# A change to a kernel

A Trainium2 kernel in raw Bass. Each change is traced through the code before it is run; then its result is given, and at the end why.

## The kernel

This version passes the check below. Parts that the changes do not touch are left out, as marked.

~~~python
from contextlib import ExitStack
import concourse.bass as bass
from concourse import mybir
ALU = mybir.AluOpType
ACT = mybir.ActivationFunctionType
AX = mybir.AxisListType.X
F32 = mybir.dt.float32
F32R = mybir.dt.float32r
BF16 = mybir.dt.bfloat16
I32 = mybir.dt.int32
U32 = mybir.dt.uint32
P = 128
BANK = 512
XS_RING = 10
# ... lines 15 to 22 left out
def build(nc, x, x_t, ctx_t, wk, wv, wq_t, wo, bo, w_router, w_expert, w_shared_in, w_shared_out, out):
    B, N, D = x.shape
    KD = D // P
    INNER = wk.shape[2]
    PAIRS = INNER // P
    M = ctx_t.shape[2] // B
    H = 2 * PAIRS
    HM = H * M
    HALF = HM // 2
    HH = H // 2
    KEYS = [min(P, HM - c) for c in range(0, HM, P)]
    KC = len(KEYS)
    SCALE = float(INNER // H) ** -0.5
    TB = N // P
    T = B * TB
    E = w_expert.shape[0]
    EW = w_expert.shape[2]
    NR = w_router.shape[1]
    SJ = w_shared_out.shape[0] // P
    SHID = SJ * P
    G4 = 4
    GT = G4 * P
    SG = 2
    ST = SG * P
    NG = T // SG
    NG_FIRST = 5
    TG = T // G4
# ... lines 50 to 65 stand in the diff
            return ctx.enter_context(nc.sbuf_tensor(name, shape, dt))
        def psum(name, shape):
# ... lines 68 to 73 left out
        with ExitStack() as early:
# ... lines 75 to 84 left out
            ws_raw = early_sb("ws_raw", [P, KD * 2 * SHID + SJ * D])
            g_low = early_sb("g_low", [P, B, KD, HM], F32R)
            filler = early_sb("filler", [P, D])
        low = sb("low", [P, KD * T * P + SJ * D], F32R)
        hs = sb("hs", [P, 2, 2, SJ, ST], F32R)
# ... lines 90 to 98 stand in the diff
        stats = sb("stats", [P, T, 6])
        moments1 = sb("moments1", [P, T, 2])
# ... lines 101 to 114 left out
        srec = sb("srec", [P, 2, H])
        probs = sb("probs", [P, 2, HM])
# ... lines 117 to 123 stand in the diff
        oh = sb("oh", [P, 2, R8, E])
        slot = sb("slot", [P, R8, E])
        slots = sb("slots", [P, 2, R8, E])
        top1 = sb("top1", [P, R8])
        top2 = sb("top2", [P, R8])
        pick = sb("pick", [P, R8])
        picked = sb("picked", [P, T, E], BF16)
        picked_before = sb("picked_before", [P, E], BF16)
        earlier = sb("earlier", [P, P], BF16)
# ... lines 133 to 139 left out
        counts = sb("counts", [1, E])
# ... lines 141 to 157 left out
        quad = psum("quad", [P, 2, 2, BANK])
        turned = psum("turned", [P, 2, BANK])
# ... lines 160 to 165 stand in the diff
        x2t_low = low[:, 0:KD * T * P].rearrange("p (k c) -> p k c", k=KD)
        wso_low = low[:, KD * T * P:].rearrange("p (j d) -> p j d", j=SJ)
        x2t, wr, wsi, wso = (x2t_high, x2t_low), (wr_high, wr_low), (wsi_high, wsi_low), (wso_high, wso_low)
# ... lines 169 to 172 left out
        for c in range(0, NI + SJ * D, SPLIT):
# ... lines 174 to 177 left out
        ws_slices.insert(0, tuple(w[:, :, :].rearrange("p k n -> p (k n)") for w in (wr_sb, wr_high, wr_low)))
# ... lines 179 to 197 left out
        names = """kv_w_in wv_in wq_in wo_in bo_in wr_in ws_in we_in rows_filled filler_set blocks_cleared
            ident_cleared ident_set kt_in_ps kt_set vt_in_ps vt_set g_in_ps g_high_set g_set vo_in_ps vo_set bo_set
            dve_link pool_link consts_set
# ... lines 201 to 208 stand in the diff
        S = {n: sem(n) for n in names}
        x_in = [sem(f"x_in{c}") for c in range(T // G4)]
        scattered = [[sem(f"scattered{g}_{c}") for c in range(2)] for g in range(TG)]
        xt_in = [sem(f"xt_in{c}") for c in range(TG)]
        xs_in = [sem(f"xs_in{c}") for c in range(XS_RING)]
        ys_sent = [sem(f"ys_sent{c}") for c in range(YS_RING)]
        results_in = [[sem(f"{c}_in{q}") for c in ("first", "second")] for q in range(T // G4)]
        def g_ps(n):
            return quad[:, min(n, 1), :, :] if n < 2 * KD - 1 else result[:, :, :]
        def vt_ps(j):
            return (turned if j < 2 else result)[:, j % 2, 0:B * M]
        def vo_ps(n):
            return (turned[:, 0, 0:D], turned[:, 1, 0:D], result[:, 0, 0:D])[n % 3]
        def shared_bank(n):
            m, last = n - NG_FIRST * SJ, (ET - 1) % 2
            if m < 0:
                return quad[:, n % 4 // 2, n % 2, :]
            return (turned[:, 1 - last, :], turned[:, last, :], quad[:, 0, 1 - last, :], quad[:, 0, last, :],
                    quad[:, 1, last, :], quad[:, 1, 1 - last, :])[m % 6]
        def out_bank(t):
            return turned[:, t % 2, :] if t >= T - SG else result[:, t % 2, :]
# ... lines 230 to 234 left out
        def _(sp):
            sp.dma_start(wk_sb[:, :, :], wk).then_inc(S["kv_w_in"], 16)
            sp.dma_start(wqt_sb[:, :, :], wq_t).then_inc(S["wq_in"], 16)
            sp.dma_start(wv_sb[:, :, :], wv).then_inc(S["wv_in"], 16)
            def load_xt(c):
                sp.dma_start(rows0[:, c * G4:(c + 1) * G4, 0:D], x_t[:, c * G4:(c + 1) * G4, :]).then_inc(xt_in[c], 16)
            load_xt(0)
            sp.dma_start(wo_sb[:, :, :], wo).then_inc(S["wo_in"], 16)
            sp.wait_ge(S["bo_cleared"], 1)
            sp.dma_start(bo_rows[0:M, :], bo.unsqueeze(0).to_broadcast([M, D])).then_inc(S["bo_in"], 16)
            for c in range(1, T // G4):
# ... lines 246 to 252 stand in the diff
            const_rows = xs_dram[CONST0:, :].rearrange("(n p) d -> p n d", p=P)
            sp.dma_start(const_rows[:, :, 0:D], filler[:, :].unsqueeze(1).to_broadcast([P, CONST_BLOCKS, D])).then_inc(S["rows_filled"], 16)
            sp.dma_start(const_rows[:, :, D:XW], spare[:, :, :]).then_inc(S["rows_filled"], 16)
            sp.wait_ge(S["pads_known"], 1)
            for e0 in range(0, E, 4):
                rows_after = [sp.value_load(pad_row[0:1, e:e + 1], min_val=0, max_val=CONST0) for e in range(e0, e0 + 4)]
                for e, row in zip(range(e0, e0 + 4), rows_after):
                    block_row = CONST0 + (E - 1 + e) * P
                    sp.dma_start(xs_dram[bass.ds(row, P), :], xs_dram[block_row:block_row + P, :]).then_inc(S["padded"], 16)
            def row_of(t):
                return sp.value_load(tile_row[0:1, t:t + 1], min_val=0, max_val=CONST0 + (E - 2) * P)
            def load(t, row):
                sp.dma_start(xs[:, t % XS_RING, :], xs_dram[bass.ds(row, P), :]).then_inc(xs_in[t % XS_RING], 16)
            sp.wait_ge(S["experts_set"], 2)
            ahead = [row_of(t) for t in range(4)]
            for g in range(TG):
                for c in range(2):
                    sp.wait_ge(scattered[g][c], 16 * G4)
            sp.wait_ge(S["padded"], 16 * E)
            for t in range(ET):
                if t >= XS_RING:
                    sp.wait_ge(S["xst_in_ps"], t - XS_RING + 1)
                    sp.wait_ge(S["kept"], t - XS_RING + 1)
# ... lines 276 to 278 left out
            for slot in range(YS_RING):
                sp.wait_ge(ys_sent[slot], 16 * len(range(slot, ET, YS_RING)))
            for q in range(T // G4):
                for c, buf in enumerate((first, second)):
                    sp.dma_start(buf[:, q * G4:(q + 1) * G4, :],
# ... lines 284 to 286 left out
            for q in range(TG - 1):
                sp.wait_ge(S["combined"], q + 1)
                b, tb = q * G4 // TB, q * G4 % TB
                sp.dma_start(out_rows[:, b, tb:tb + G4, :], x_all[:, q * G4:(q + 1) * G4, :]).then_inc(S["out_stored"], 16)
            sp.wait_ge(S["combined"], TG)
            last_stores = ((T - 4, 2), (T - 2, 1), (T - 1, 1))
            for t, size in last_stores:
                sp.wait_ge(S["shared_added"], t + size)
                b, tb = t // TB, t % TB
                sp.dma_start(out_rows[:, b, tb:tb + size, :], x_all[:, t:t + size, :]).then_inc(S["out_stored"], 16)
            sp.wait_ge(S["out_stored"], 16 * (TG - 1 + len(last_stores)))
        @block.gpsimd
        def _(pool):
# ... lines 300 to 306 left out
            pool.memset(ident[:, :], 0.0).then_inc(S["ident_cleared"], 1)
            pool.memset(bo_rows[:, :], 0.0).then_inc(S["bo_cleared"], 1)
            pool.memset(filler[:, :], 0.0).then_inc(S["filler_set"], 1)
            linked(pool.memset(spare[:, :, :], 0.0))
            pool.iota(spare[:, :, 0].bitcast(I32), pattern=[[P, CONST_BLOCKS]], base=2 * T * P, channel_multiplier=1).then_inc(S["filler_set"], 1)
# ... lines 312 to 317 stand in the diff
            linked(pool.iota(rows0[:, :, D].bitcast(I32), pattern=[[1, T]], base=0, channel_multiplier=T))
            linked(pool.iota(rank_first[:, :], pattern=[[-1, E]], base=E, channel_multiplier=0,
# ... lines 320 to 339 left out
            def rstd(t):
                pool.wait_ge(S["var2_set"], t + 1)
                pool.tensor_tensor(rstd2[:, t:t + 1], var2[:, t:t + 1], exponent[:, :], ALU.pow).then_inc(S["rstd2_set"], 1)
                pool.wait_ge(S["rstd2_set"], t + 1)
                pool.tensor_tensor(offset2[:, t:t + 1], minus_mean[:, t:t + 1], rstd2[:, t:t + 1],
                                   ALU.mult).then_inc(S["offset2_set"], 1)
# ... lines 346 to 370 left out
            def stamp_first(r):
                batch = slice(r * R8, (r + 1) * R8)
                pool.wait_ge(S["weights_set"], 2 * (r + 1))
                pool.tensor_copy(rows0[:, batch, D + 1], w12[:, 0, batch]).then_inc(S["stamped"], 1)
                pool.wait_ge(S["pos_set"], r + 1)
                pool.wait_ge(S["stamped"], 5 * r + 1)
            def stamp_second(g):
                group = slice(g * G4, (g + 1) * G4)
                pool.wait_ge(scattered[g][0], 16 * G4)
                pool.iota(rows0[:, group, D].bitcast(I32), pattern=[[1, G4]], base=T * P + g * G4,
                          channel_multiplier=T).then_inc(S["stamped"], 1)
                pool.tensor_copy(rows0[:, group, D + 1], w12[:, 1, group]).then_inc(S["stamped"], 1)
                r, h = g * G4 // R8, g % (R8 // G4)
                pool.wait_ge(S["stamped"], 5 * r + 1 + 2 * (h + 1))
            def scatter(g, c, part=range(G4)):
                for t in range(g * G4 + part[0], g * G4 + part[-1] + 1):
                    pool.indirect_dma_start(xs_dram, bass.IndirectOffsetOnAxis(pos[:, c, t:t + 1], 0),
                                            rows0[:, t, :], None).then_inc(scattered[g][c], 16)
            def step(t):
                if t + 4 < T:
# ... lines 391 to 402 stand in the diff
                    rstd_first(2 + t // G4, 2 * G4 + t - 1, 2 * G4 + t + 3)
# ... lines 404 to 412 stand in the diff
            scatter(1, 1)
            stamp_first(1)
            scatter(2, 0)
            scatter(3, 0)
            stamp_second(2)
            scatter(2, 1)
            stamp_second(3)
            scatter(3, 1)
# ... lines 421 to 425 left out
        def _(pe):
            mm, transpose = nc.tensor.matmul, nc.tensor.transpose
            def kv_t(w, ps_of, ready):
                for j in range(PAIRS):
                    for k in range(KD):
                        last = mm(ps_of(j), w[:, k, j * P:(j + 1) * P], ctx_sb[:, k, :],
                                  start=(k == 0), stop=(k == KD - 1))
                    last.then_inc(ready, 1)
            def fold_q(n):
# ... lines 435 to 439 left out
                for j in range(PAIRS):
                    c = (j % 2) * 2 * M
                    last = mm(g_ps(n)[:, j // 2, c:c + 2 * M], wqt_sb[:, j, k * P:(k + 1) * P],
                              kt_sb[:, j, b, :, :].rearrange("p a m -> p (a m)"), start=True, stop=True)
                last.then_inc(S["g_in_ps"], 1)
            def fold_o(b, slices=range(KC)):
                for c in slices:
# ... lines 447 to 452 left out
                    for j in pairs:
                        last = mm(vo_ps(n)[0:KEYS[c], :], vt_sb[:, j, b, c * P:c * P + KEYS[c]], wo_sb[:, j, :],
                                  start=(j == pairs[0]), stop=(j == pairs[-1]))
                    last.then_inc(S["vo_in_ps"], 1)
            def scores(t):
# ... lines 458 to 460 left out
                for half in range(2):
                    for k in range(KD):
                        for a, b in PASSES:
                            last = mm(quad[:, t % 2, half, 0:HALF], xt[a][:, t % 2, k, :],
                                      gk[b][:, t // TB, k, half * HALF:(half + 1) * HALF],
                                      start=(k == 0 and (a, b) == PASSES[0]), stop=(k == KD - 1 and (a, b) == PASSES[-1]))
                last.then_inc(S["scores_in_ps"], 1)
            def turn_probs(t):
                pe.wait_ge(S["probs_set"], t + 1)
                if t >= 1:
                    pe.wait_ge(S["pt_set"], t)
                for c in range(KC):
                    last = transpose(turned_flat[0:KEYS[c], c * P:(c + 1) * P], probs[:, t % 2, c * P:c * P + KEYS[c]], ident[:, :])
                last.then_inc(S["pt_in_ps"], 1)
            def attend(t):
                pe.wait_ge(S["pt_set"], t + 1)
                if t >= 1:
                    pe.wait_ge(S["x2_set"], t)
                for c in range(KC):
                    last = mm(result_x, pt_sb[0:KEYS[c], c, :], vo_sb[0:KEYS[c], t // TB, c, :],
                              start=(c == 0), stop=(c == KC - 1))
                last.then_inc(S["attn_in_ps"], 1)
            def turn_xn2(t):
                pe.wait_ge(S["xn2_set"], t + 1)
                if t >= 1:
                    pe.wait_ge(S["x2t_low_set"], t)
                for k in range(KD):
                    last = transpose(result[:, 1, k * P:(k + 1) * P], rows0[:, t, k * P:(k + 1) * P], ident[:, :])
                last.then_inc(S["xn2t_in_ps"], 1)
            pe.wait_ge(S["warm_set"], 1)
            for n in range(WARM):
                mm(result[:, 1, 0:P], warm_sb[:, :], warm_sb[:, :], start=True, stop=True)
            pe.wait_ge(S["kv_w_in"], 32)
            kv_t(wk_sb, lambda j: quad[:, j // 2, j % 2, 0:B * M], S["kt_in_ps"])
# ... lines 495 to 511 left out
            pe.wait_ge(S["g_set"], B * KD)
            fold_o(1)
# ... lines 514 to 529 stand in the diff
                if r >= 1:
                    pe.wait_ge(S["before_set"], r)
                out3 = at.rearrange("p (t e) -> p t e", e=E)
                mm(at, earlier[:, :], picked[:, r * R8:(r + 1) * R8, :].rearrange("p t e -> p (t e)"), start=True, stop=False)
                if r >= 1:
                    mm(out3, ones[:, :], picked_before[:, :].unsqueeze(1).to_broadcast([P, R8, E]), start=False, stop=False)
                for n in range(R8 - 1):
                    later = R8 - 1 - n
                    last = mm(out3[:, n + 1:, :], ones[:, :], picked[:, r * R8 + n, :].unsqueeze(1).to_broadcast([P, later, E]),
                              start=False, stop=(n == R8 - 2))
                last.then_inc(S["ranks_in_ps"], 1)
            def count(at):
                r = TR - 1
                pe.wait_ge(S["picked_set"], r + 1)
                pe.wait_ge(S["before_set"], r)
# ... lines 545 to 563 stand in the diff
                    shared_in(0, (0,))
                if t == T - 2:
# ... lines 566 to 582 stand in the diff
                for j in slices:
                    n = g * SJ + j
                    m, last_tile = n - NG_FIRST * SJ, ET - 1
                    if 4 <= n and m < 0:
                        pe.wait_ge(S["hp_set"], n - 3)
                    if 0 <= m < 2:
                        pe.wait_ge(S["xst_set"], last_tile + m)
                    if 2 <= m < 4:
                        pe.wait_ge(S["eh_set"], last_tile + m - 2)
                    if 4 <= m < 6:
                        pe.wait_ge(S["eht_set"], ET)
                    if 6 <= m:
                        pe.wait_ge(S["hp_set"], n - 5)
                    for half in range(2):
                        c = half * SHID + j * P
                        for k in range(KD):
                            for a, b in PASSES:
                                last = mm(shared_bank(n)[:, half * ST:(half + 1) * ST], wsi[a][:, k, c:c + P],
                                          x2t[b][:, k, g * ST:(g + 1) * ST],
                                          start=(k == 0 and (a, b) == PASSES[0]), stop=(k == KD - 1 and (a, b) == PASSES[-1]))
                    last.then_inc(S["shared_in_ps"], 1)
            def shared_out(g):
                pe.wait_ge(S["hs_set"], (g + 1) * SJ)
                for t in range(SG):
                    n = g * SG + t
                    if 2 <= n < T - SG:
                        pe.wait_ge(S["shared_added"], n - 1)
                    for j in range(SJ):
                        for a, b in PASSES:
                            last = mm(out_bank(n)[:, 0:D], hs[:, g % 2, a, j, t * P:(t + 1) * P], wso[b][:, j, :],
                                      start=(j == 0 and (a, b) == PASSES[0]), stop=(j == SJ - 1 and (a, b) == PASSES[-1]))
# ... lines 614 to 638 stand in the diff
            def weights_at(t):
                return pe.value_load(expert_off[0:1, t:t + 1], min_val=0, max_val=(E - 1) * EW)
            def turn_xs(t):
                pe.wait_ge(xs_in[t % XS_RING], (t // XS_RING + 1) * 16)
                for k in range(KD):
                    last = transpose(turned[:, t % 2, k * P:(k + 1) * P], xs[:, t % XS_RING, k * P:(k + 1) * P], ident[:, :])
                last.then_inc(S["xst_in_ps"], 1)
            def expert_in(t, off):
                pe.wait_ge(S["xst_set"], t + 1)
                for k in range(KD):
                    last = mm(quad[:, 0, t % 2, 0:2 * P], xst[:, t % 2, k, :], we_flat[:, bass.ds(off + k * 2 * P, 2 * P)],
                              start=(k == 0), stop=(k == KD - 1))
                last.then_inc(S["gu_in_ps"], 1)
            def turn_h(t):
                pe.wait_ge(S["eh_set"], t + 1)
                transpose(quad[:, 1, t % 2, 0:P], eh[:, t % 2, :], ident[:, :]).then_inc(S["eht_in_ps"], 1)
            def expert_out(t, off):
# ... lines 656 to 658 left out
                mm(result[:, t % 2, 0:D], eht[:, t % 2, :], we_flat[:, bass.ds(off + KD * 2 * P, D)],
                   start=True, stop=True).then_inc(S["y_in_ps"], 1)
            pe.wait_ge(S["experts_set"], 2)
# ... lines 662 to 668 left out
            pe.wait_ge(S["shared_added"], NG_FIRST * SG)
            for t in range(ET):
# ... lines 671 to 677 left out
                if t >= ET - 2:
                    shared_in(NG_FIRST, (t - ET + 2,))
# ... lines 680 to 687 left out
        def _(act):
            copy = nc.scalar.copy
# ... lines 690 to 706 left out
            def xt_out(t):
# ... lines 708 to 711 left out
                copy(xt_high[:, t % 2, :, :].rearrange("p k c -> p (k c)"), rows0[:, t, 0:D]).then_inc(S["xt_high_set"], 1)
            def vo_out(n):
                act.wait_ge(S["vo_in_ps"], n + 1)
                b, c = n // KC, n % KC
                copy(vo_sb[0:KEYS[c], b, c, :], vo_ps(n)[0:KEYS[c], :]).then_inc(S["vo_set"], 1)
# ... lines 717 to 739 left out
            def pt_out(t):
                act.wait_ge(S["pt_in_ps"], t + 1)
                copy(pt_sb[:, 0:KC - 1, :].rearrange("p c k -> p (c k)"), turned[:, 0, :])
                copy(pt_sb[0:KEYS[-1], KC - 1, :], turned[0:KEYS[-1], 1, 0:P]).then_inc(S["pt_set"], 1)
            def xn2t_out(t):
                act.wait_ge(S["xn2t_in_ps"], t + 1)
                copy(x2t_high[:, :, bass.ds(t * P, P)],
                     result[:, 1, 0:KD * P].rearrange("p (k c) -> p k c", k=KD)).then_inc(S["xn2t_set"], 1)
            def apply2(t):
# ... lines 749 to 759 stand in the diff
                                     scale=0.5).then_inc(S["side_set"], 1)
            def load_expert_weights(n):
                if n == 0:
                    act.wait_ge(S["scores_in_ps"], T)
                    act.wait_ge(S["ws_split"], len(ws_slices))
                    act.wait_ge(S["rows_filled"], 32)
                share = slice(n * (E // WE_PARTS), (n + 1) * (E // WE_PARTS))
                act.dma_start(we_sb[:, share, :], w_expert.rearrange("e p n -> p e n")[:, share, :]).then_inc(S["we_in"], 16)
            def step(t):
                pt_out(t)
                if t + 2 < T:
# ... lines 771 to 787 stand in the diff
                    for n in SPLITS[t]:
                        split_high(n)
            def split_high(n):
                raw, high, _ = ws_slices[n]
                if n == 0:
# ... lines 793 to 800 stand in the diff
                    act.wait_ge(S["hp_set"], n - 1)
                nc.scalar.activation(sg[:, n % 2, :], shared_bank(n)[:, 0:ST], ACT.Silu).then_inc(S["silu_set"], 1)
            def hs_high(n):
                g, j = n // SJ, n % SJ
                act.wait_ge(S["hp_set"], n + 1)
                if g >= 2:
                    act.wait_ge(S["down_in_ps"], (g - 1) * SG)
                copy(hs[:, g % 2, HIGH, j, :], hp[:, n % 2, :]).then_inc(S["hs_high_set"], 1)
# ... lines 809 to 830 stand in the diff
                act.wait_ge(S["xst_in_ps"], t + 1)
                if t >= 2:
                    act.wait_ge(S["gu_in_ps"], t - 1)
                copy(xst[:, t % 2, :, :].rearrange("p k c -> p (k c)"), turned[:, t % 2, 0:D]).then_inc(S["xst_set"], 1)
            def expert_silu(t):
# ... lines 836 to 838 left out
                nc.scalar.activation(esg[:, t % 2, :], quad[:, 0, t % 2, 0:P], ACT.Silu).then_inc(S["esg_set"], 1)
            def y_out(t):
# ... lines 841 to 844 left out
                nc.scalar.activation(ys[:, t % YS_RING, :], result[:, t % 2, 0:D], ACT.Copy,
# ... lines 846 to 851 left out
            for t in range(ET):
# ... lines 853 to 857 left out
                if t == ET - 2:
                    shared_silu(NG_FIRST * SJ)
            for n in range(NG_FIRST * SJ + 1, NG * SJ):
                shared_next(n)
            hs_high(NG * SJ - 1)
        @block.vector
        def _(dve):
# ... lines 865 to 875 left out
            for j in range(PAIRS):
                dve.wait_ge(S["kt_in_ps"], j + 1)
                for a in range(2):
                    q = slice(a * P // 2, (a + 1) * P // 2)
                    v.tensor_copy(kt_sb[q, j, :, a, :],
                                  quad[q, j // 2, j % 2, 0:B * M].rearrange("p (b m) -> p b m", b=B)).then_inc(S["kt_set"], 1)
# ... lines 882 to 950 left out
            def residual(t):
                dve.wait_ge(S["attn_in_ps"], t + 1)
                v.tensor_tensor(x_all[:, t, :], result_x, x_all[:, t, :], ALU.add).then_inc(S["x2_set"], 1)
            def norm2_stats(t):
                dve.wait_ge(S["x2_set"], t + 1)
                v.bn_stats(stats2[:, :], x_all[:, t, :]).then_inc(S["stats2_set"], 1)
# ... lines 957 to 963 left out
            def x2t_rest(t):
                dve.wait_ge(S["xn2t_set"], t + 1)
# ... lines 966 to 975 stand in the diff
                return slice(r * R8, (r + 1) * R8)
            def best_of(l, top):
                linked(v.tensor_reduce(top, l, AX, ALU.max))
                linked(v.tensor_tensor(eq[:, :, :], l, te(top), ALU.is_equal))
                marked(v.tensor_tensor(eq[:, :, :], eq[:, :, :], rank_first[:, :].unsqueeze(1).to_broadcast([P, R8, E]), ALU.mult))
            def first_of_best(c):
                wait_marked()
                linked(v.tensor_reduce(pick[:, :], eq[:, :, :], AX, ALU.max))
                linked(v.tensor_tensor(oh[:, c, :, :], eq[:, :, :], te(pick[:, :]), ALU.is_equal))
# ... lines 985 to 991 stand in the diff
                marked(v.scalar_tensor_tensor(lg2[:, :, :], oh[:, 0, :, :], MASKED, lg[:, batch(r), 0:E], ALU.mult, ALU.add))
# ... lines 993 to 995 left out
            def choose_second(r):
                first_of_best(1)
                v.tensor_tensor(picked[:, batch(r), :], oh[:, 0, :, :], oh[:, 1, :, :], ALU.add).then_inc(S["picked_set"], 1)
                v.tensor_tensor(gap[:, batch(r)], top2[:, :], top1[:, :], ALU.subtract).then_inc(S["gaps_set"], 1)
            def count_before(r):
                dve.wait_ge(S["picked_set"], r + 1)
                with nc.allow_low_precision(reason="counts up to 16 are exact in bfloat16"):
                    v.tensor_reduce(picked_before[:, :], picked[:, batch(r), :].rearrange("p t e -> p e t"), AX,
                                    ALU.add).then_inc(S["before_set"], 1)
            def weights(r):
                dve.wait_ge(S["side_set"], r + 1)
                v.tensor_scalar(w12[:, 0, batch(r)], side[:, batch(r)], -0.5, 0.5, ALU.mult, ALU.add).then_inc(S["weights_set"], 1)
                v.tensor_scalar(w12[:, 1, batch(r)], side[:, batch(r)], 0.5, 0.5, ALU.mult, ALU.add).then_inc(S["weights_set"], 1)
            def add_regions(r, at):
                dve.wait_ge(S["ranks_in_ps"], r + 1)
                v.tensor_tensor(slot[:, :, :], at.rearrange("p (t e) -> p t e", e=E),
                                region_row[:, :].unsqueeze(1).to_broadcast([P, R8, E]), ALU.add).then_inc(S["ranked"], 1)
            def positions(r):
                dve.wait_ge(S["ranked"], r + 1)
# ... lines 1015 to 1042 stand in the diff
                    sums(t + 2)
                if second:
# ... lines 1045 to 1056 stand in the diff
                    norm1_var(2 * G4 + t - 1, 2 * G4 + t + 3, norm1_stats(2 * G4 + t + 1, 2 * G4 + t + 3))
            def hs_product(n):
                dve.wait_ge(S["silu_set"], n + 1)
                if n >= 2:
                    dve.wait_ge(S["hs_high_set"], n - 1)
                    dve.wait_ge(S["hs_set"], n - 1)
                v.tensor_tensor(hp[:, n % 2, :], sg[:, n % 2, :], shared_bank(n)[:, ST:2 * ST],
                                ALU.mult).then_inc(S["hp_set"], 1)
            def hs_rest(n):
                g, j = n // SJ, n % SJ
# ... lines 1067 to 1071 left out
            def shared_h(n):
                hs_product(n)
                hs_rest(n - 1)
            def add_shared(t):
                dve.wait_ge(S["down_in_ps"], t + 1)
                v.scalar_tensor_tensor(x_all[:, t, :], out_bank(t)[:, 0:D], sgate[:, t:t + 1],
# ... lines 1078 to 1108 stand in the diff
            marked(v.tensor_tensor(steps[:, :, 0:T], counts[:, :].unsqueeze(2).to_broadcast([1, E, T]),
                                   step_rows[:, :].unsqueeze(1).to_broadcast([1, E, T]), ALU.is_gt))
            shared_h(9)
# ... lines 1112 to 1115 left out
            shared_h(10)
            wait_marked()
            linked(v.tensor_reduce(tiles_until[:, :], steps[:, :, :], AX, ALU.add))
            shared_h(11)
# ... lines 1120 to 1123 left out
            shared_h(12)
            wait_marked()
            marked(v.tensor_reduce(ewf[:, :], past[:, :, :], AX, ALU.add))
            shared_h(13)
            wait_marked()
            marked(v.tensor_tensor(past[:, :, :], past[:, :, :], skip[:, :].unsqueeze(1).to_broadcast([1, ET, E]), ALU.mult))
            shared_h(14)
            wait_marked()
            linked(v.tensor_scalar(ewf[:, :], ewf[:, :], float(E - 1), float(EW), ALU.min, ALU.mult))
            v.tensor_copy(expert_off[:, :], ewf[:, :]).then_inc(S["experts_set"], 1)
            marked(v.tensor_reduce(rowf[:, :], past[:, :, :], AX, ALU.add))
            shared_h(15)
            wait_marked()
            v.tensor_tensor(tile_row[:, :], rowf[:, :], tile_first[:, :], ALU.add).then_inc(S["experts_set"], 1)
            add_shared(4)
            add_shared(5)
            for g in range(4, NG_FIRST):
                for n in range(g * SJ, (g + 1) * SJ):
                    shared_h(n)
                for t in range((g - 1) * SG, g * SG):
                    add_shared(t)
            hs_rest(NG_FIRST * SJ - 1)
            for t in range((NG_FIRST - 1) * SG, NG_FIRST * SG):
# ... lines 1147 to 1150 left out
            def expert_h(t):
# ... lines 1152 to 1154 left out
                v.tensor_tensor(eh[:, t % 2, :], esg[:, t % 2, :], quad[:, 0, t % 2, P:2 * P], ALU.mult).then_inc(S["eh_set"], 1)
            def eht_out(t):
# ... lines 1157 to 1159 left out
                v.tensor_copy(eht[:, t % 2, :], quad[:, 1, t % 2, 0:P]).then_inc(S["eht_set"], 1)
# ... lines 1161 to 1171 left out
            def add_choices(q):
# ... lines 1173 to 1179 left out
                v.tensor_tensor(x_all[:, group, :], x_all[:, group, :], second[:, group, :], ALU.add).then_inc(S["combined"], 1)
# ... lines 1181 to 1197 left out
            dve.wait_ge(S["combined"], TG)
            for t in range(T - 4, T):
                add_shared(t)
def kernel(**inputs):
# ... lines 1202 to 1206 left out
    B, N, D = x.shape
    M = c.shape[1]
    gate, up, down = a["L0_ffn_We_gate"], a["L0_ffn_We_up"], a["L0_ffn_We_down"]
    E, HID, _ = gate.shape
    KD = D // P
# ... lines 1212 to 1239 left out
~~~

## The check

Each version is built for the chip and then run in the instruction-level simulator with its race detector on. The run must end, and the outputs must be finite and agree with the reference within bounds. A version can fail by a data race, a semaphore race, a deadlock, NaN or inf, wrong values, a read of memory that it has not written, or a refusal by the build. The simulator fills memory that was never written with NaN and refuses most reads of bytes that still belong to an earlier tile.

## Change 1, to the kernel above

~~~diff
--- before.py
+++ after.py
@@ -50,16 +50,14 @@
     R8 = 8
     TR = T // R8
     ET = 2 * T + E - 1
-    SCORE_W = NR + 1
     XW = D + 4
     REGION = T * P + P
     CONST0 = E * REGION
     CONST_BLOCKS = 2 * E - 1
     xs_dram = nc.dram_tensor("tokens_by_expert", (CONST0 + CONST_BLOCKS * P, XW), F32, kind="Internal").ap()
     results_dram = nc.dram_tensor("results", ((2 * T + CONST_BLOCKS) * P, D), F32, kind="Internal").ap()
-    LOGITS_AT = (6, 10)
-    TURNED_AT = (7, 11)
-    RANKS_AT = T - 2
+    ROUTE_AT = R8 + 2
+    LOGIT_W = 18
     WARM = 56
     with ExitStack() as ctx:
         def sb(name, shape, dt=F32):
@@ -90,9 +88,9 @@
         wsi_low = sb("wsi_low", [P, KD, 2 * SHID], F32R)
         expert_bufs = sb("expert_bufs", [P, B * KD * HM + B * KC * D])
         we_sb = sb("we_sb", [P, E, EW])
-        wr_sb = sb("wr_sb", [P, KD, NR])
-        wr_high = sb("wr_high", [P, KD, NR], F32R)
-        wr_low = sb("wr_low", [P, KD, NR], F32R)
+        wr_sb = sb("wr_sb", [P, KD, LOGIT_W])
+        wr_high = sb("wr_high", [P, KD, LOGIT_W], F32R)
+        wr_low = sb("wr_low", [P, KD, LOGIT_W], F32R)
         wsi_high = sb("wsi_high", [P, KD, 2 * SHID], F32R)
         wso_high = sb("wso_high", [P, SJ, D], F32R)
         ident = sb("ident", [P, P])
@@ -117,7 +115,6 @@
         pt_sb = sb("pt_sb", [P, KC, P])
         sg = sb("sg", [P, 2, ST])
         hp = sb("hp", [P, 2, ST])
-        lt_sb = sb("lt", [NR, GT])
         lg = sb("lg", [P, T, NR])
         lg2 = sb("lg2", [P, R8, E])
         eq = sb("eq", [P, R8, E])
@@ -160,6 +157,9 @@
         result = psum("result", [P, 2, BANK])
         turned_flat = turned[:, :, :].rearrange("p a n -> p (a n)")
         result_x = result[:, 0, 0:D]
+        logits_ps = result[:, 1, D:D + R8 * LOGIT_W].rearrange("p (t n) -> p t n", t=R8)
+        ranks_ps = (quad[:, 1, 1, 0:R8 * E], turned[:, 1, P:P + R8 * E])
+        counts_ps = turned[:, 1, 3 * P:3 * P + E]
         vt_sb = vt_all[:, :].rearrange("p (j b c) -> p j b c", j=PAIRS, b=B)
         we_flat = we_sb[:, :, :].rearrange("p e n -> p (e n)")
         second = we_flat[:, 0:T * D].rearrange("p (t d) -> p t d", t=T)
@@ -201,8 +201,8 @@
             var1_set rstd1_set wq_mean_set wq_set xt_high_set xt_set scores_in_ps max_found shifted exps_set summed recip_set probs_set
             pt_in_ps pt_set attn_in_ps x2_set stats2_set moments2_set var2_set rstd2_set offset2_set
             xn2_set xn2t_in_ps xn2t_set
-            lt_in_ps lt_set logits_in_ps lg_set picked_set before_set ranks_in_ps ranked gaps_set side_set weights_set
-            pos_set tgate_set counted pads_known padded experts_set stamped bo_cleared
+            logits_in_ps lg_set picked_set before_set ranks_in_ps ranked gaps_set side_set weights_set
+            pos_set tgate_set counted pads_known padded experts_set stamped bo_cleared wr_cleared
             ws_high_set ws_split x2t_low_set shared_in_ps silu_set hp_set hs_high_set hs_set down_in_ps shared_added
             xst_in_ps xst_set gu_in_ps esg_set eh_set eht_in_ps eht_set y_in_ps ys_set kept
             first_added combined out_stored warm_set""".split()
@@ -246,7 +246,8 @@
                 b, tb = c * G4 // TB, c * G4 % TB
                 sp.dma_start(x_all[:, c * G4:(c + 1) * G4, :], rows(x)[:, b, tb:tb + G4, :]).then_inc(x_in[c], 16)
                 load_xt(c)
-            sp.dma_start(wr_sb[:, :, :], w_router.rearrange("(k p) n -> p k n", p=P)).then_inc(S["wr_in"], 16)
+            sp.wait_ge(S["wr_cleared"], 1)
+            sp.dma_start(wr_sb[:, :, 0:NR], w_router.rearrange("(k p) n -> p k n", p=P)).then_inc(S["wr_in"], 16)
             sp.dma_start(ws_raw[:, 0:NI].rearrange("p (k n) -> p k n", k=KD), w_shared_in.rearrange("(k p) n -> p k n", p=P)).then_inc(S["ws_in"], 16)
             sp.dma_start(ws_raw[:, NI:].rearrange("p (j n) -> p j n", j=SJ), w_shared_out.rearrange("(j p) n -> p j n", p=P)).then_inc(S["ws_in"], 16)
             sp.wait_ge(S["filler_set"], 2)
@@ -312,6 +313,7 @@
             pool.wait_ge(S["ident_cleared"], 1)
             pool.affine_select(out=ident[:, :], in_=ident[:, :], compare_op=ALU.not_equal, fill=1.0, base=0,
                                pattern=[[-1, P]], channel_multiplier=1).then_inc(S["ident_set"], 1)
+            pool.memset(wr_sb[:, :, :], 0.0).then_inc(S["wr_cleared"], 1)
             pool.memset(vt_all[:, :], 0.0).then_inc(S["blocks_cleared"], 1)
             linked(pool.memset(exponent[:, :], RSQRT))
             linked(pool.memset(rows0[:, :, D:XW], 0.0))
@@ -391,12 +393,6 @@
                     xt_rest(t + 4)
                 if t + 2 < T:
                     normalize(t + 2, t % 2)
-                if t == T - 1:
-                    pool.wait_ge(S["rows_filled"], 32)
-                    stamp_first(0)
-                    scatter(0, 0, range(0, 3))
-                if t == T:
-                    scatter(0, 0, range(3, G4))
                 if 1 <= t:
                     rstd(t - 1)
                 if t in (1, 5):
@@ -404,9 +400,18 @@
                 if t < SPLIT_STEPS:
                     for n in SPLITS[t]:
                         split_low(n)
-            for t in range(T + 1):
+            for t in range(T - 2):
                 step(t)
-            scatter(1, 0)
+            pool.wait_ge(S["rows_filled"], 32)
+            stamp_first(0)
+            scatter(0, 0, range(0, 2))
+            rstd(T - 3)
+            scatter(0, 0, range(2, G4))
+            scatter(1, 0, range(0, 1))
+            rstd(T - 2)
+            scatter(1, 0, range(1, 3))
+            rstd(T - 1)
+            scatter(1, 0, range(3, G4))
             stamp_second(0)
             scatter(0, 1)
             stamp_second(1)
@@ -514,16 +519,12 @@
             scores(2)
             pe.wait_ge(S["vo_set"], B * (KC - 1))
             pe.wait_ge(S["bo_set"], B)
-            def logits(g, bank):
+            def logits(t):
+                pe.wait_ge(S["x2t_low_set"], t + 1)
                 for k in range(KD):
                     for a, b in PASSES:
-                        last = mm(bank[0:NR, :], wr[a][:, k, :], x2t[b][:, k, g * GT:(g + 1) * GT],
+                        last = mm(logits_ps[:, t % R8, :], x2t[a][:, k, t * P:(t + 1) * P], wr[b][:, k, :],
                                   start=(k == 0 and (a, b) == PASSES[0]), stop=(k == KD - 1 and (a, b) == PASSES[-1]))
-                last.then_inc(S["lt_in_ps"], 1)
-            def turn_logits(g, bank):
-                pe.wait_ge(S["lt_set"], g + 1)
-                for n in range(G4):
-                    last = transpose(bank[:, n * SCORE_W:n * SCORE_W + NR], lt_sb[:, n * P:(n + 1) * P], ident[0:NR, 0:NR])
                 last.then_inc(S["logits_in_ps"], 1)
             def ranks(r, at):
                 pe.wait_ge(S["picked_set"], r + 1)
@@ -545,19 +546,14 @@
                 mm(at, ones[:, :], picked_before[:, :], start=True, stop=False)
                 for n in range(R8):
                     mm(at, ones[:, :], picked[:, r * R8 + n, :], start=False, stop=(n == R8 - 1))
-            result_1 = result[:, 1, :]
             def step(t):
                 turn_probs(t)
                 if t + 3 < T:
                     scores(t + 3)
-                if t in LOGITS_AT or t in TURNED_AT:
-                    pe.wait_ge(S["x2t_low_set"], t - 2)
-                if t == 6:
+                if t == 3:
                     pe.wait_ge(S["ws_split"], 1)
-                if t in LOGITS_AT:
-                    logits(LOGITS_AT.index(t), result_1)
-                if t in TURNED_AT:
-                    turn_logits(TURNED_AT.index(t), result_1)
+                if t == ROUTE_AT:
+                    logits(t - 3)
                 if t == T - 3:
                     pe.wait_ge(S["ws_split"], len(ws_slices))
                     pe.wait_ge(S["shifted"], T - 1)
@@ -566,17 +562,16 @@
                     shared_in(0, (1,))
                 if t == T - 1:
                     pe.wait_ge(S["shifted"], T)
-                    pe.wait_ge(S["x2t_low_set"], T - G4)
-                    logits(2, quad[:, 1, 0, :])
+                    shared_in(0, (2,))
                 attend(t)
-                if t in LOGITS_AT:
-                    pe.wait_ge(S["lt_set"], LOGITS_AT.index(t) + 1)
-                if t in TURNED_AT:
-                    pe.wait_ge(S["lg_set"], TURNED_AT.index(t) + 1)
-                if t == RANKS_AT:
+                if t >= 3 and t != ROUTE_AT:
+                    logits(t - 3)
+                if t == T - 3:
                     pe.wait_ge(S["consts_set"], 1)
                     pe.wait_ge(S["shifted"], T)
-                    ranks(0, quad[:, 1, 1, 0:R8 * E])
+                    ranks(0, ranks_ps[0])
+                if t == ROUTE_AT:
+                    pe.wait_ge(S["lg_set"], 1)
                 if t >= 2:
                     turn_xn2(t - 2)
             def shared_in(g, slices=range(SJ)):
@@ -614,25 +609,25 @@
                     last.then_inc(S["down_in_ps"], 1)
             for t in range(T):
                 step(t)
-            pe.wait_ge(S["lt_set"], TG - 1)
-            shared_in(0, (2,))
-            turn_xn2(T - 2)
-            pe.wait_ge(S["pt_set"], T)
-            turn_logits(TG - 2, turned[:, 1, :])
             pe.wait_ge(S["ranked"], 1)
             shared_in(0, (3,))
+            turn_xn2(T - 2)
+            logits(T - 3)
+            shared_in(1, (0,))
             turn_xn2(T - 1)
-            pe.wait_ge(S["x2t_low_set"], T)
-            logits(TG - 1, turned[:, 0, :])
-            shared_in(1, (0,))
-            pe.wait_ge(S["lg_set"], TG - 1)
-            turn_logits(TG - 1, turned[:, 1, :])
-            shared_in(1, (1, 2, 3))
+            logits(T - 2)
+            shared_in(1, (1,))
+            logits(T - 1)
+            shared_in(1, (2, 3))
+            pe.wait_ge(S["lg_set"], TR)
             shared_out(0)
-            pe.wait_ge(S["lg_set"], TG)
-            count(turned[:, 1, 3 * P:3 * P + E])
-            ranks(TR - 1, turned[:, 1, P:P + R8 * E])
-            for g in range(2, NG_FIRST):
+            shared_in(2, (0,))
+            pe.wait_ge(S["pt_set"], T)
+            count(counts_ps)
+            ranks(TR - 1, ranks_ps[1])
+            shared_in(2, range(1, SJ))
+            shared_out(1)
+            for g in range(3, NG_FIRST):
                 shared_in(g)
                 shared_out(g - 1)
             shared_out(NG_FIRST - 1)
@@ -749,11 +744,10 @@
                 act.wait_ge(S["offset2_set"], t + 1)
                 nc.scalar.activation(rows0[:, t, 0:D], x_all[:, t, :], ACT.Identity, bias=offset2[:, t:t + 1],
                                      scale=rstd2[:, t:t + 1]).then_inc(S["xn2_set"], 1)
-            def logits_out(g, bank):
-                act.wait_ge(S["lt_in_ps"], g + 1)
-                if g >= 1:
-                    act.wait_ge(S["logits_in_ps"], g)
-                copy(lt_sb[:, :], bank[0:NR, :]).then_inc(S["lt_set"], 1)
+            def logits_out(r):
+                batch = slice(r * R8, (r + 1) * R8)
+                act.wait_ge(S["logits_in_ps"], (r + 1) * R8)
+                copy(lg[:, batch, :], logits_ps[:, :, 0:NR]).then_inc(S["lg_set"], 1)
             def gap_tanh(r):
                 act.wait_ge(S["gaps_set"], r + 1)
                 nc.scalar.activation(side[:, r * R8:(r + 1) * R8], gap[:, r * R8:(r + 1) * R8], ACT.Tanh,
@@ -771,17 +765,20 @@
                     exps(t + 2)
                 if t + 4 < T:
                     xt_out(t + 4)
-                if t in LOGITS_AT:
-                    logits_out(LOGITS_AT.index(t), result[:, 1, :])
-                if t == T - 1:
-                    logits_out(TG - 2, quad[:, 1, 0, :])
                 if t >= 2:
                     apply2(t - 2)
                 if t >= T - 3:
                     load_expert_weights(t - T + 3)
+                if t == ROUTE_AT:
+                    logits_out(0)
+                if t == T - 2:
+                    shared_silu(0)
+                if t == T - 1:
+                    shared_silu(1)
+                    hs_high(0)
                 if t >= 2:
                     xn2t_out(t - 2)
-                if t == RANKS_AT:
+                if t == T - 3:
                     gap_tanh(0)
                     nc.scalar.activation(silu_seed[:, :], exponent[:, :], ACT.Silu)
                 if t < SPLIT_STEPS:
@@ -793,8 +790,6 @@
                     act.wait_ge(S["ws_in"], 32)
                     act.wait_ge(S["wr_in"], 16)
                 copy(high, raw).then_inc(S["ws_high_set"], 1)
-            for t in range(T):
-                step(t)
             def shared_silu(n):
                 act.wait_ge(S["shared_in_ps"], n + 1)
                 if n >= 2:
@@ -809,22 +804,23 @@
             def shared_next(n):
                 shared_silu(n)
                 hs_high(n - 1)
+            for t in range(T):
+                step(t)
             apply2(T - 2)
             load_expert_weights(3)
-            shared_silu(0)
+            shared_next(2)
             xn2t_out(T - 2)
+            shared_next(3)
             apply2(T - 1)
             xn2t_out(T - 1)
-            shared_next(1)
-            shared_next(2)
-            logits_out(TG - 1, turned[:, 0, :])
-            shared_next(3)
-            act.wait_ge(S["lg_set"], TG)
+            shared_next(4)
+            logits_out(1)
+            shared_next(5)
+            act.wait_ge(S["lg_set"], TR)
             nc.scalar.activation(tgate[:, :], lg[:, :, E], ACT.Tanh, scale=0.5).then_inc(S["tgate_set"], 1)
-            shared_next(4)
-            shared_next(5)
+            shared_next(6)
             gap_tanh(TR - 1)
-            for n in range(6, NG_FIRST * SJ):
+            for n in range(7, NG_FIRST * SJ):
                 shared_next(n)
             hs_high(NG_FIRST * SJ - 1)
             def xst_out(t):
@@ -966,10 +962,6 @@
                 tile = bass.ds(t * P, P)
                 v.tensor_tensor(x2t_low[:, :, tile], result[:, 1, 0:KD * P].rearrange("p (k c) -> p k c", k=KD),
                                 x2t_high[:, :, tile].bitcast(F32), ALU.subtract).then_inc(S["x2t_low_set"], 1)
-            def logits_read(g, bank):
-                dve.wait_ge(S["logits_in_ps"], g + 1)
-                v.tensor_copy(lg[:, g * G4:(g + 1) * G4, :],
-                              bank[:, 0:G4 * SCORE_W].rearrange("p (t n) -> p t n", n=SCORE_W)[:, :, 0:NR]).then_inc(S["lg_set"], 1)
             def te(z):
                 return z.unsqueeze(2).to_broadcast([P, R8, E])
             def batch(r):
@@ -985,7 +977,7 @@
             def best(r):
                 if r == 0:
                     dve.wait_ge(S["consts_set"], 1)
-                dve.wait_ge(S["lg_set"], (r + 1) * (R8 // G4))
+                dve.wait_ge(S["lg_set"], r + 1)
                 best_of(lg[:, batch(r), 0:E], top1[:, :])
             def choose_first(r):
                 first_of_best(0)
@@ -1015,28 +1007,25 @@
                 linked(v.tensor_tensor(slots[:, :, :, :], oh[:, :, :, :], slot[:, :, :].unsqueeze(1).to_broadcast([P, 2, R8, E]), ALU.mult))
                 with nc.allow_low_precision(reason="one term of each sum is a whole number, the others are zero"):
                     v.tensor_reduce(pos[:, :, batch(r)], slots[:, :, :, :], AX, ALU.add).then_inc(S["pos_set"], 1)
-            result_1 = result[:, 1, :]
             def step(t):
                 softmax = t + 2 < T
                 second = 1 <= t <= T
-                if t == T - 1:
-                    weights(0)
+                if second:
+                    residual(t - 1)
+                if t == ROUTE_AT:
+                    x2t_rest(t - 3)
                 if softmax:
                     maxima(t + 2)
                     shift(t + 2)
                 if second:
-                    residual(t - 1)
-                if 3 <= t:
+                    norm2_stats(t - 1)
+                if 3 <= t and t != ROUTE_AT:
                     x2t_rest(t - 3)
-                if t == RANKS_AT - 2:
-                    best(0)
-                if t == RANKS_AT - 1:
+                if t == ROUTE_AT + 1:
                     choose_first(0)
-                if t == RANKS_AT:
                     second_best(0)
+                if t == ROUTE_AT + 2:
                     choose_second(0)
-                if second:
-                    norm2_stats(t - 1)
                 if second:
                     norm2_moments(t - 1)
                 if softmax:
@@ -1045,12 +1034,17 @@
                     norm2_var(t - 1)
                 if softmax:
                     invert(t + 2)
-                if t in TURNED_AT:
-                    logits_read(TURNED_AT.index(t), result_1)
-                if t == RANKS_AT:
+                if t == ROUTE_AT:
+                    best(0)
+                if t == T - 3:
+                    add_regions(0, ranks_ps[0])
+                    positions(0)
+                    weights(0)
+                if t == T - 2:
                     count_before(0)
-                    add_regions(0, quad[:, 1, 1, 0:R8 * E])
-                    positions(0)
+                    hs_product(0)
+                if t == T - 1:
+                    shared_h(1)
                 if t in (0, 4):
                     norm1_stats(2 * G4 + t, 2 * G4 + t + 2)
                 if t in (1, 5):
@@ -1078,31 +1072,27 @@
                                        x_all[:, t, :], ALU.mult, ALU.add).then_inc(S["shared_added"], 1)
             for t in range(T + 1):
                 step(t)
-            logits_read(TG - 2, turned[:, 1, :])
+            shared_h(2)
             x2t_rest(T - 2)
-            hs_product(0)
+            shared_h(3)
             x2t_rest(T - 1)
-            shared_h(1)
-            shared_h(2)
-            logits_read(TG - 1, turned[:, 1, :])
+            shared_h(4)
             best(1)
             choose_first(1)
-            shared_h(3)
+            shared_h(5)
             second_best(1)
-            shared_h(4)
+            shared_h(6)
             choose_second(1)
-            shared_h(5)
             dve.wait_ge(S["tgate_set"], 1)
             linked(v.tensor_scalar(sgate[:, :], tgate[:, :], 0.5, 0.5, ALU.mult, ALU.add))
-            shared_h(6)
+            shared_h(7)
             weights(1)
-            add_regions(1, turned[:, 1, P:P + R8 * E])
+            add_regions(1, ranks_ps[1])
             dve.wait_ge(S["ranks_in_ps"], TR)
-            v.tensor_copy(counts[:, :], turned[0:1, 1, 3 * P:3 * P + E]).then_inc(S["counted"], 1)
+            v.tensor_copy(counts[:, :], counts_ps[0:1, :]).then_inc(S["counted"], 1)
             dve.wait_ge(S["counted"], 1)
             v.tensor_tensor(pad_row[:, :], counts[:, :], region_row[0:1, :], ALU.add).then_inc(S["pads_known"], 1)
             positions(1)
-            shared_h(7)
             add_shared(0)
             add_shared(1)
             shared_h(8)
~~~

### Trace

1. The hunks in order.
   - Constants: `ROUTE_AT = R8 + 2` and `LOGIT_W = 18` replace the logits/turned/ranks step numbers.
   - SBUF: `wr_sb`, `wr_high`, `wr_low` widen to 18 columns; `lt_sb` goes.
   - PSUM: `logits_ps` is in `result` bank 1 from column D; `ranks_ps` is in `quad[1,1]` and `turned[1]`; `counts_ps` is in `turned[1]`.
   - Semaphores: `lt_in_ps`, `lt_set` go; `wr_cleared` comes.
   - Sync: the router load waits for `wr_cleared` and fills 0:NR.
   - Pool: adds a memset of `wr_sb`; stamping and scatter follow T-2 steps, mixed with the last `rstd` calls.
   - PE: per-tile `logits(t)`, no logit transposes, shared_in slice 2 moved into the loop, a new tail.
   - ACT: `logits_out(r)` copies eight tiles; first shared silu calls move into steps 14 and 15.
   - DVE: `logits_read` goes; routing moves to steps 10 to 13, shared products to 14 and 15.

2. Sizes. `T // G4`, `R8 = 8`, `TR` and the old step numbers fit T = 16, TG = 4, TR = 2, so ROUTE_AT = 10. `lg[:, :, E]` needs NR > E, and the old SCORE_W = NR + 1 with LOGIT_W = 18 fits NR = 17, E = 16. `logits_ps` spans D to D + 144. With D = 256, that is columns 256 to 399 of a 512-column bank. The transposes of `turn_xn2` use columns 0 to 255 of the same bank.

3. Are the padding columns written? `pool.memset(wr_sb[:, :, :], 0.0)` increments `wr_cleared`, Sync waits for 1, and the DMA writes 0:17. Column 17 stays zero and the split of slice 0 carries it into high and low. The read of column 17 closes on the memset. The SPLITS contents are left out, so the exact step at which `ws_split` reaches 1 for the new wait at PE step 3 is not visible.

4. Does one tile's start flag damage another tile's logits? Each `logits(t)` is a whole group, start on its first pass and stop on its last, and nothing else issues inside it. The Trainium skill's PSUM page says the flag clears bits over the bank, not data. Finished columns therefore survive later starts.

5. Loop trip t = 3: `logits(0)` waits `x2t_low_set` >= 1, so `x2t_rest(0)` is finished, and that waited for `xn2t_set`, so ACT's read is finished too. Then `turn_xn2(1)` issues. No reader of bank 1 is active while `logits(0)` writes.

6. Trip t = 10: `logits(7)` waits for 8 from DVE's early `x2t_rest(7)`. ACT runs `apply2(8)`, then `logits_out(0)` at `logits_in_ps` >= 8. PE waits `lg_set` >= 1 before `turn_xn2(8)`. DVE's `best(0)` needs only that `lg_set`. ACT's `exps(12)` needs `shift(12)`, which DVE issues after `x2t_rest(7)`; that needs only step-9 products. No cycle here, and the bank is quiet when PE resumes.

7. Trip t = 13: `choose_second(0)` at DVE step 12 gives `picked_set` 1. PE runs shared slice 0 into `quad[0,0]` after `shifted` >= 15, then `ranks(0)` into `quad[1,1]` after `shifted` >= 16, which DVE issues at step 13 before `add_regions(0)`. DVE's `weights(0)` waits for ACT's `gap_tanh(0)`, which follows `xn2t_out(11)`; that needs `turn_xn2(11)`, after `ranks(0)`. Its `apply2(11)` needs `rstd(11)` from Pool step 12. No cycle.

8. Pool: steps 0 to 13 give `rstd` up to 12; the tail gives 13, 14 and 15. `stamp_first(0)` needs `pos_set` 1 and `weights_set` 2, both from DVE step 13, which needs no `rstd` beyond 11. Scatter parts are tiles 0-1, 2-3, 4, 5-6, 7, eight in all, so `scattered[0][0]` and `scattered[1][0]` each reach 64. The count closes.

9. Steps 14 and 15: `shared_silu(0)` reads `quad[0,0]` while PE writes `quad[0,1]`; `hs_product(0)` waits for `silu_set` 1. At step 15 slice 2 goes to `quad[1,0]` after `shifted` >= 16. `hs_high(0)` waits `hp_set` 1 from DVE step 14. Different banks, ordered readers.

10. PE tail. The lines are `turn_xn2(T - 2)`, `logits(T - 3)`, `shared_in(1, (0,))`, `turn_xn2(T - 1)`, `logits(T - 2)`. The order is now the reverse of the loop's. `turn_xn2(14)` waits `x2t_low_set` >= 14 and raises `xn2t_in_ps` to 15. `logits(13)` follows at once and waits `x2t_low_set` >= 14, already met by the transpose before it.

11. Who reads bank 1 then? ACT's tail has `xn2t_out(T - 2)`: `act.wait_ge(S["xn2t_in_ps"], t + 1)`, that is 15, then a copy from `result[:, 1, 0:KD * P]`. DVE's `x2t_rest(14)` reads the same columns after `xn2t_set` 15. Does PE wait for either before `logits(13)`? That would need `xn2t_set` or `x2t_low_set` >= 15; the printed wait is for 14. Nothing orders the copy with the matmuls.

12. The bytes are disjoint: logits tile 13 sits at 256 + 5*18 = 346 to 363, the copy reads 0 to 255. The bank and all four quadrants are the same. The Trainium skill's PSUM page says a TensorE write and a ScalarE or VectorE read in one bank and quadrant collide even at disjoint columns, and that semaphores must guard by bank. `logits(13)` holds KD times the PASSES matmuls, issued straight after the transposes that release ACT.

13. Could ACT be held elsewhere? Before `xn2t_out(14)` it runs `shared_next(2)`, needing `shared_in_ps` 3 from PE step 15 and `hp_set` 2 from DVE step 15. Nothing there depends on `logits(13)`, so ACT may be ready the moment `xn2t_in_ps` reaches 15. The delay is timing, not order.

14. The same shape repeats: `turn_xn2(15)`, then `logits(14)` with `x2t_low_set` >= 15, already met, against `xn2t_out(15)` and `x2t_rest(15)`. `logits(15)` waits for 16 and is safe.

15. Remaining tail: `pe.wait_ge(S["lg_set"], TR)` comes before `shared_out(0)` uses `result`, so `logits_out(1)` is finished. `count` and `ranks(1)` wait for `pt_set` T and `picked_set` 2. DVE reaches `choose_second(1)` after `shared_h(6)`, whose slice 6 PE issued earlier. `shared_out(1)` needs `hs_set` 8 from `shared_h(8)`, whose slice 8 precedes `count`. No cycle is found.

16. Weighing. The loop protects `result` bank 1 by issuing logits before the next transpose. The tail drops that order, leaving TensorE writes unordered with ScalarE and VectorE reads of the bank. Routing dependencies and values otherwise trace cleanly. The forecast is a PSUM bank conflict at `logits(T - 3)` against `xn2t_out(T - 2)`. The remaining doubt is whether the two accesses are reported although their columns differ.

Verdict before the run: it fails with a data race (chance of passing: 24 in 100).

### Result

The version failed with a data race.

~~~text
PsumBankConflict: PSUM bank conflict (core 0): Activation READ(result) and the earlier PE WRITE(result) both use PSUM bank 7, partitions 0-31, and nothing orders them: the earlier instruction is PE instruction #626 and engine Activation is only synchronized with PE instructions through #620.
Prior Instruction I-2373 :  PE Matmult out=[dt.float32@result_set+858:[[1024, 128], [1, 18]]] in=[dt.float32r@wr_high_set+18:[[36, 128], [1, 18]], dt.float32r@low_set+3712:[[5120, 128], [1, 128]]] start_tensor_calc=False stop_tensor_calc=True tile_size=(128, 128) tile_position=(0, 0)  update:S[logits_in_ps]++1
Current Instruction I-4935 : ACT TensorCopy wait:S[xn2t_in_ps]>=15 out=[dt.float32r@x2t_high_set+1792:[[4096, 128], [2048, 2], [1, 128]]] in=[dt.float32@result_set+512:[[1024, 128], [1, 256]]]  update:S[xn2t_set]++1
~~~

## Trying a fix

Steps 10 to 12 found it: PE #626 is `logits(13)`'s last matmul (858 = 512 + 346), unordered with ACT's copy after `xn2t_in_ps` 15, synchronized only through #620. Both tail pairs, including step 14's, need logits before the next transpose, behind `x2t_low_set`.

~~~diff
--- before.py
+++ after.py
@@ -612,9 +612,9 @@
             pe.wait_ge(S["ranked"], 1)
             shared_in(0, (3,))
+            logits(T - 3)
             turn_xn2(T - 2)
-            logits(T - 3)
             shared_in(1, (0,))
+            logits(T - 2)
             turn_xn2(T - 1)
-            logits(T - 2)
             shared_in(1, (1,))
             logits(T - 1)
~~~

`logits(13)` now follows `x2t_low_set` 14, and `xn2t_out(14)` waits for the transpose issued after it; `logits(14)` stands likewise behind 15. Both waits already held the transposes at these places, so no new cycle arises, and the semaphore counts are unchanged. `logits(15)` already waits for 16. The remaining risk is a later fault in the shared or routing tail that the early stop hid; its printed waits trace cleanly, so passing is likely. Chance of passing: 85 in 100.

The patched version passed the check.

The pass confirms that the new order clears the conflict and that the printed counts still close; the patched version was not run on a chip. It cures the fault, adding no wait. The word "need" above is too strong: by the printed waits, a wait for `x2t_low_set` 15 between `turn_xn2(T - 2)` and `logits(T - 3)`, as step 11 names it, would order that pair too, and one for 16 the second pair; neither was run. It gives up having `turn_xn2(T - 2)` and `turn_xn2(T - 1)` queued ahead of those logits. The second swap mends step 14's place, which no run tested alone.

## Why change 1 failed

The deciding rule is the checker's, and the Trainium skill's PSUM page has it too: two engines in one bank and quadrant must be ordered even on disjoint columns. Before the change the tail's logits went to `turned` and those of the loop's last step to `quad`; after the loop's earlier ones, in `result_1`, PE waited for `lt_set` or `lg_set` before `turn_xn2`. A chip is at risk: that page reports an error status and mostly wrong read data.

The trace in hindsight. The forecast was right, and for the right cause: steps 10 to 12 decided it. Step 6 is false in "`best(0)` needs only that `lg_set`": for r == 0 it also waits for `consts_set` 1. Step 1 is false in "routing moves to steps 10 to 13": `count_before(0)` stands at T - 2, step 14. The result settles the doubt in step 16: the checker works by bank, not by column. Step 2's T, NR and D were inferred from unprinted shapes; the message supports D = 256, T = 16 and width 18. Step 3 rested partly on left-out SPLITS lines.

To carry over. When matmuls are given spare columns of a PSUM bank that another engine reads or writes in the same quadrants, check at every call site, loop and tail alike, that waits order the matmuls and each of those accesses, one way or the other.
